# A change to a kernel

A Trainium2 kernel in Tile for eight cores. Each change is traced through the code before it is run; then its result is given, and at the end why.

## The inputs

From the reference program:

~~~python
kernel_name = 'mk_seq_postln_d1_jaxref_r4_0c1eed'
~~~

The reference program's inputs, by name, type and shape, before any split over the cores:

~~~text
L0_attn_x: bfloat16 [2, 2048, 256]
L0_attn_Wd: bfloat16 [256, 256]
L0_attn_bd: bfloat16 [256]
L0_attn_Wi: bfloat16 [256, 256]
L0_attn_bi: bfloat16 [256]
L0_attn_gamma: bfloat16 [256]
L0_attn_beta: bfloat16 [256]
L0_ffn_Wg: bfloat16 [8, 256]
L0_ffn_routing_bias: bfloat16 [8]
L0_ffn_W1: bfloat16 [8, 682, 256]
L0_ffn_W2: bfloat16 [8, 682, 256]
L0_ffn_W3: bfloat16 [8, 256, 682]
L0_ffn_Ws1: bfloat16 [682, 256]
L0_ffn_Ws2: bfloat16 [682, 256]
L0_ffn_Ws3: bfloat16 [256, 682]
~~~

## The kernel

This version passes the check below.

~~~python
import numpy as np
import concourse.bass as bass
from concourse import mybir
BF = mybir.dt.bfloat16
F32 = mybir.dt.float32
ALU = mybir.AluOpType
ACT = mybir.ActivationFunctionType
X = mybir.AxisListType.X
H = 682
D = 256
REM = H - 640
EPS = 1e-5
C8 = ("core_a", "core_b", "hbm")
GROUPS = [list(range(8))]
def input_shard_spec():
    return {
        "L0_attn_x": ("core_a", ("core_b", "hbm"), None),
        "L0_ffn_W1": (C8, None, None),
        "L0_ffn_W2": (C8, None, None),
        "L0_ffn_W3": (C8, None, None),
    }
SHARED = 8
def _tables():
    import ml_dtypes
    mask = np.zeros((8, 16), dtype=np.float32)
    for p in range(8):
        for r in range(8):
            mask[p, r] = float(r // 4 == p // 4 and r < p)
    mask[:, 8:16] = 1.0 - mask[:, 0:8]
    return mask
def kernel(tc, ins, outs):
    from contextlib import ExitStack
    with ExitStack() as st:
        eng = mybir.EngineType
        st.enter_context(tc.manual_schedule(engines={eng.PE, eng.Activation, eng.DVE, eng.Pool, eng.SP}))
        _body(tc, ins, outs, st)
def _body(tc, ins, outs, st):
    nc = tc.nc
    x = ins["L0_attn_x"]
    out = outs[0]
    mask_np = _tables()
    mask_d = nc.inline_tensor(mask_np, name="k_mask")
    sb = st.enter_context(tc.sbuf_pool(name="sb", bufs=1))
    wk = st.enter_context(tc.sbuf_pool(name="wk", bufs=4))
    ps = st.enter_context(tc.psum_pool(name="ps", bufs=4))
    pm_ = st.enter_context(tc.psum_pool(name="pm", bufs=2))
    py = st.enter_context(tc.psum_pool(name="py", bufs=2))
    ident = sb.tile([128, 128], BF, name="ident")
    wT = sb.tile([9, 512], BF, name="wT")
    dr = st.enter_context(tc.tile_pool(name="dr", bufs=1, space=bass.MemoryType.DRAM))
    wT_d = dr.tile([9, 512], BF, name="wT_d")
    wB = sb.tile([128, 3, 512], BF, name="wB")
    wX = sb.tile([128, 2, 128], BF, name="wX")
    mask = sb.tile([128, 16], F32, name="mask")
    xrow = sb.tile([128, 4, D], BF, name="xrow")
    wd = sb.tile([128, 2, D], BF, name="wd")
    wi = sb.tile([128, 2, D], BF, name="wi")
    bd = sb.tile([128, 2], BF, name="bd")
    bi = sb.tile([128, D], BF, name="bi")
    rb = sb.tile([128, 8], BF, name="rb")
    gam = sb.tile([128, D], BF, name="gam")
    bet = sb.tile([128, D], BF, name="bet")
    wgn = sb.tile([8, D], BF, name="wgn")
    wgT = sb.tile([128, 2, 8], BF, name="wgT")
    w1s = sb.tile([128, 6, D], BF, name="w1s")
    w2s = sb.tile([128, 6, D], BF, name="w2s")
    w3s = sb.tile([128, 2, H], BF, name="w3s")
    w1o = sb.tile([128, 6, D], BF, name="w1o")
    w2o = sb.tile([128, 6, D], BF, name="w2o")
    w3o = sb.tile([128, 2, H], BF, name="w3o")
    stage = sb.tile([128, 5, 768], BF, name="stage")
    stage_s = sb.tile([128, 5, 768], BF, name="stage_s")
    stage_r = sb.tile([128, 6, REM], BF, name="stage_r")
    recv = [sb.tile([128, 8, 768], BF, name=f"recv{c}") for c in range(5)]
    recv_r = sb.tile([128, 9, 6, REM], BF, name="recv_r")
    wrem = sb.tile([128, 6, 384], BF, name="wrem")
    warm = sb.tile([128, 512], BF, name="warm")
    cs = sb.tile([128, 4], F32, name="cs")
    crecv = sb.tile([128, 8, 4], F32, name="crecv")
    w3rem = sb.tile([126, 3, D], BF, name="w3rem")
    orow = sb.tile([128, 4, D], BF, name="orow")
    obuf = [sb.tile([128, 8, D], BF, name=f"obuf{i}") for i in range(4)]
    zero = sb.tile([128, 512], F32, name="zero")
    def load(q, dst, src):
        q.dma_start(out=dst, in_=src)
    def rows(a):
        return a[0:640, :].rearrange("(t p) d -> p t d", p=128)
    def bcast(a):
        return a.unsqueeze(0).to_broadcast([128, D])
    own = [ins["L0_ffn_W1"][0], ins["L0_ffn_W2"][0], ins["L0_ffn_W3"][0]]
    shr = [ins["L0_ffn_Ws1"][:, :], ins["L0_ffn_Ws2"][:, :], ins["L0_ffn_Ws3"][:, :]]
    nc.vector.memset(bi[:], 0.0)
    nc.vector.memset(warm[:], 1.0)
    xv = x[0].rearrange("(t p) d -> p t d", p=128)
    load(nc.sync, xrow[:, 0:2, :], xv[:, 0:2, :])
    load(nc.scalar, xrow[:, 2:4, :], xv[:, 2:4, :])
    nc.scalar.preload_act_table(ACT.Sigmoid)
    load(nc.sync, wd[:], ins["L0_attn_Wd"][:].rearrange("(k p) e -> p k e", p=128))
    load(nc.sync, wi[:], ins["L0_attn_Wi"][:].rearrange("(k p) e -> p k e", p=128))
    load(nc.scalar, bd[:], ins["L0_attn_bd"][:].rearrange("(k p) -> p k", p=128))
    load(nc.sync, w1o[:, 0:5, :], rows(own[0]))
    load(nc.sync, w2o[:, 0:5, :], rows(own[1]))
    load(nc.sync, w3o[:], own[2].rearrange("(k p) h -> p k h", p=128))
    load(nc.sync, w1s[:, 0:5, :], rows(shr[0]))
    load(nc.sync, w2s[:, 0:5, :], rows(shr[1]))
    pid = nc.sync.partition_id()
    load(nc.sync, mask[:], mask_d[bass.ds(pid, 1), :].to_broadcast([128, 16]))
    load(nc.sync, wgn[:], ins["L0_ffn_Wg"][:, :])
    load(nc.sync, gam[:], bcast(ins["L0_attn_gamma"][:]))
    load(nc.sync, bet[:], bcast(ins["L0_attn_beta"][:]))
    load(nc.sync, rb[:], ins["L0_ffn_routing_bias"][:].unsqueeze(0).to_broadcast([128, 8]))
    def late_loads():
        load(nc.sync, w3s[:], shr[2].rearrange("(k p) h -> p k h", p=128))
        for w, a in ((w1o, own[0]), (w2o, own[1]), (w1s, shr[0]), (w2s, shr[1])):
            load(nc.sync, w[0:REM, 5, :], a[640:H, :])
    nc.gpsimd.memset(ident[:], 1.0)
    nc.gpsimd.affine_select(
        ident[:], ident[:], pattern=[[-1, 128]], compare_op=ALU.is_equal, fill=0.0, base=0, channel_multiplier=1
    )
    load(nc.gpsimd, bi[0:1, :], ins["L0_attn_bi"][:].unsqueeze(0))
    nc.gpsimd.memset(zero[:], 0.0)
    nc.gpsimd.memset(wrem[:, :, 378:384], 0.0)
    for w in (w1o, w2o, w1s, w2s):
        nc.vector.memset(w[:, 5, :], 0.0)
    pq = [sb.tile([128, 2, 192], F32, name=f"pq{i}") for i in range(2)]
    for v in pq:
        nc.gpsimd.memset(v[:, :, 0:64], 1.0)
    nhalf = sb.tile([128, 1], F32, name="nhalf")
    nc.vector.memset(nhalf[:], -0.5)
    eps_t = sb.tile([128, 1], F32, name="eps_t")
    nc.vector.memset(eps_t[:], EPS)
    cc = st.enter_context(
        tc.collective(
            replica_groups=GROUPS,
            shared_outs=[
                crecv[:],
                *[r[:] for r in recv],
                recv_r[:, 0:8],
                *[o[:] for o in obuf],
            ],
            sems=12,
        )
    )
    s_carry, s_w, s_r, s_o = cc.sems[0], cc.sems[1:6], cc.sems[6:7], cc.sems[7:12]
    def warm_up(n):
        pw = pm_.tile([128, 512], F32, name="pwarm", tag="m")
        for _ in range(n):
            nc.tensor.matmul(pw[:], warm[:, 0:128], warm[:], start=True, stop=True)
    warm_up(3)
    xT = sb.tile([128, 2, 512], BF, name="xT")
    xpt = [ps.tile([128, 2, 256], BF, name="pt", tag="h") for _ in range(2)]
    pd = [py.tile([128, 2, 256], F32, name="pd", tag="y") for _ in range(2)]
    bdf = sb.tile([128, 2], F32, name="bdf")
    dec = sb.tile([128, 2, 512], F32, name="dec")
    hl = sb.tile([128, 2, 512], BF, name="hl")
    pp = sb.tile([128, 2, 512], BF, name="pp")
    for h in range(2):
        for k in range(2):
            for i in range(2):
                nc.tensor.transpose(
                    xpt[h][:, k, i * 128 : (i + 1) * 128], xrow[:, 2 * h + i, k * 128 : (k + 1) * 128], ident[:]
                )
        for k in range(2):
            nc.vector.tensor_copy(xT[:, k, 256 * h : 256 * h + 256], xpt[h][:, k, :])
    xb = sb.tile([128, 4, D], F32, name="xb")
    for t in (0, 2):
        nc.scalar.mul(xb[:, t : t + 2, :], xrow[:, t : t + 2, :], 2.0)
    nc.scalar.copy(bdf[:], bd[:])
    def proj(w, p, m, h, start):
        for k in range(2):
            nc.tensor.matmul(
                p,
                w[:, k, m * 128 : (m + 1) * 128],
                xT[:, k, 256 * h : 256 * h + 256],
                start=start and k == 0,
                stop=k == 1,
            )
    pi = {}
    dec2 = sb.tile([128, 2, 256], F32, name="dec2")
    dec4 = sb.tile([128, 2, 192], F32, name="dec4")
    def make_xb(t0):
        v = xb[:, t0 : t0 + 2, :]
        nc.gpsimd.tensor_tensor(v, v, bet[:].unsqueeze(1).to_broadcast([128, 2, D]), ALU.add)
    def halves(h):
        return slice(256 * h, 256 * h + 256)
    def scan(dst, m, h, data, ident_el, op):
        init = ident_el if h == 0 else dst[:, m, 255:256]
        nc.vector.tensor_tensor_scan(dst[:, m, halves(h)], dec[:, m, halves(h)], data, init, ALU.mult, op)
    for h in range(2):
        for m in range(2):
            p = pi[m, h] = ps.tile([128, 512], F32, name="pi", tag="h")[:, 0:256]
            proj(wd, pd[m][:, h, :], m, h, True)
            nc.scalar.activation(dec[:, m, halves(h)], pd[m][:, h, :], ACT.Sigmoid, bias=bdf[:, m : m + 1])
            nc.tensor.matmul(p, bi[:, m * 128 : (m + 1) * 128], warm[:, 0:256], start=True, stop=False)
            proj(wi, p, m, h, False)
            scan(hl, m, h, p, 0.0, ALU.add)
            d = dec[:, m, halves(h)]
            whole = (m, h) == (0, 1)
            d2 = dec4[:, 0, 64:192] if whole else dec2[:, m, 128 * h : 128 * h + 128]
            nc.gpsimd.tensor_tensor(d2, d[:, 0:128], d[:, 128:256], ALU.mult)
            if not whole:
                nc.gpsimd.tensor_tensor(dec4[:, m, 64 * h : 64 * h + 64], d2[:, 0:64], d2[:, 64:128], ALU.mult)
    def transpose_rem(w1, w2, w3, dst):
        pt = pm_.tile([128, 4, REM], F32, name="pwr", tag="m")
        for i, w in enumerate((w1, w2)):
            for k in range(2):
                nc.tensor.matmul(
                    pt[:, 2 * i + k, :], w[:, 5, k * 128 : (k + 1) * 128], ident[:, 0:REM],
                    start=(i == 0 and k == 0), stop=True, skip_group_check=True,
                )
        nc.scalar.copy(dst[:, 0:4, :], pt[:])
        nc.scalar.copy(dst[:, 4:6, :], w3[:, :, 640:H])
    def transpose_w12(c, w1, w2, pt):
        for i, w in enumerate((w1, w2)):
            for k in range(2):
                nc.tensor.transpose(
                    pt[:, (2 * i + k) * 128 : (2 * i + k + 1) * 128], w[:, c, k * 128 : (k + 1) * 128], ident[:]
                )
    def transpose_w3(c, w3, pt):
        for k in range(2):
            nc.tensor.transpose(pt[:, k * 128 : (k + 1) * 128], w3[:, k, c * 128 : (c + 1) * 128], ident[:])
    pw = {}
    def transpose_own(c):
        pw[c] = ps.tile([128, 768], BF, name="pw", tag="h")
        transpose_w12(c, w1o, w2o, pw[c])
        transpose_w3(c, w3o, pw[c][:, 512:768])
    def stage_own(c, a=0, b=768):
        nc.scalar.copy(stage[:, c, a:b], pw[c][:, a:b])
    def transpose_shared(c):
        pt = pm_.tile([128, 512], BF, name="pws", tag="m")
        transpose_w12(c, w1s, w2s, pt)
        nc.scalar.copy(stage_s[:, c, 0:512], pt[:])
    def transpose_shared_w3(c0, c1, copy, pool=(ps, "h")):
        pt = pool[0].tile([128, c1 - c0, 256], BF, name="pws3", tag=pool[1])
        for c in range(c0, c1):
            transpose_w3(c, w3s, pt[:, c - c0, :])
        copy(stage_s[:, c0:c1, 512:768], pt[:])
    transpose_own(0)
    stage_own(0)
    nc.gpsimd.tensor_copy(cs[:, 2:4], hl[:, :, 511])
    for m, n in ((0, 192), (1, 128)):
        nc.vector.tensor_reduce(cs[:, m : m + 1], dec4[:, m, 0:n], X, ALU.mult)
    inc = cc.remote_dma_broadcast_einops(
        crecv[:], cs[:], remote_sem=s_carry, repeat="R p f -> S p R f"
    )
    cc.wait_inc(s_carry, inc, acquire=[crecv[:]])
    nc.gpsimd.tensor_copy(w3s[0:1, 0, 0:4], cs[0:1, :])
    late_loads()
    def scan_pp(m, a, b):
        init = 1.0 if a == 0 else pp[:, m, a - 1 : a]
        nc.vector.tensor_tensor_scan(pp[:, m, a:b], dec[:, m, a:b], zero[:, a:b], init, ALU.mult, ALU.add)
    scan_pp(0, 0, 256)
    scan_pp(1, 0, 256)
    scan_pp(0, 256, 384)
    def send_chunk(c):
        inc = cc.remote_dma_broadcast_einops(recv[c][:], stage[:, c, :], remote_sem=s_w[c], repeat="R p f -> S p R f")
        cc.wait_inc(s_w[c], inc, acquire=[recv[c][:]])
    send_chunk(0)
    def step(i, a, dst):
        nc.gpsimd.tensor_tensor(dst, a[:, :, 64:192], a[:, :, 64 - 2**i : 192 - 2**i], ALU.mult)
    nc.gpsimd.tensor_copy(pq[1][:, :, 64:65], dec[:, :, 384:385])
    nc.gpsimd.tensor_tensor(pq[1][:, :, 65:192], dec[:, :, 385:512], dec[:, :, 384:511], ALU.mult)
    for i in range(1, 6):
        step(i, pq[i % 2], pq[1 - i % 2][:, :, 64:192])
        if i == 1:
            make_xb(0)
    nc.scalar.preload_act_table(ACT.Abs_reciprocal_sqrt)
    transpose_own(1)
    stage_own(1)
    send_chunk(1)
    def send_rem():
        inc = cc.remote_dma_broadcast_einops(
            recv_r[:, 0:8].rearrange("p r j f -> p r (j f)"),
            stage_r[:].rearrange("p j f -> p (j f)"),
            remote_sem=s_r[0],
            repeat="R p f -> S p R f",
        )
        cc.wait_inc(s_r[0], inc, acquire=[recv_r[:, 0:8]])
    pst = [py.tile([128, 2, D], F32, name="pst", tag="y") for _ in range(2)]
    def states(t, src, rhs, first, last):
        for m in range(2):
            nc.tensor.matmul(
                pst[t // 2][:, t % 2, m * 128 : (m + 1) * 128],
                src[:, m, t * 128 : (t + 1) * 128],
                rhs[m],
                start=(first and t % 2 == 0 and m == 0),
                stop=last,
                skip_group_check=True,
            )
    for t in range(4):
        states(t, hl, [ident[:], ident[:]], True, False)
    warm_up(4)
    pg = pm_.tile([128, 2, 8], BF, name="pg", tag="m")
    for k in range(2):
        nc.tensor.transpose(pg[:, k, :], wgn[:, k * 128 : (k + 1) * 128], ident[0:8, 0:8])
    nc.scalar.copy(wgT[:], pg[:])
    transpose_own(2)
    stage_own(2)
    send_chunk(2)
    transpose_own(3)
    transpose_shared(0)
    transpose_shared(1)
    pmk = sb.tile([128, 8, 2], F32, name="pmk")
    hm = sb.tile([128, 8, 2], F32, name="hm")
    mb, mi = (mask[:, i : i + 8].unsqueeze(2).to_broadcast([128, 8, 2]) for i in (0, 8))
    nc.vector.tensor_tensor(pmk[:], crecv[:, :, 0:2], mi, ALU.max)
    nc.vector.tensor_tensor(hm[:], crecv[:, :, 2:4], mb, ALU.mult)
    car = sb.tile([128, 2, 8], F32, name="car")
    for m in range(2):
        nc.vector.tensor_tensor_scan(car[:, m, :], pmk[:, :, m], hm[:, :, m], 0.0, ALU.mult, ALU.add)
    dcar = [sb.tile([128, 128], BF, name=f"dcar{m}") for m in range(2)]
    for m in range(2):
        nc.vector.tensor_scalar(dcar[m][:], ident[:], car[:, m, 7:8], None, ALU.mult)
    def carried(t):
        states(t, pp, [dcar[0][:], dcar[1][:]], False, True)
    carried(0)
    scan_pp(1, 256, 384)
    f = pp[:, :, 383:384].to_broadcast([128, 2, 64])
    nc.gpsimd.tensor_tensor(pq[0][:, :, 64:128], pq[0][:, :, 64:128], f, ALU.mult)
    step(6, pq[0], pp[:, :, 384:512])
    make_xb(2)
    def make_wrem():
        nc.gpsimd.tensor_copy(
            wrem[:, :, 0:378].rearrange("p j (e f) -> p j e f", e=9), recv_r[:].rearrange("p e j f -> p j e f")
        )
    x1 = [sb.tile([128, D], BF, name=f"x1_{t}") for t in range(4)]
    x1T = [sb.tile([128, 2, 128], BF, name=f"x1T{t}") for t in range(4)]
    S = [dict() for _ in range(4)]
    def stats(src):
        stt = wk.tile([128, 6], F32, name="stt")
        mv = wk.tile([128, 2], F32, name="mv", bufs=8)
        nc.vector.bn_stats(stt[:], src)
        nc.vector.bn_aggr(mv[:], stt[:])
        return mv
    def rstd(mv, eng):
        rs = wk.tile([128, 1], F32, name="rs", bufs=8)
        eng.tensor_scalar(rs[:], mv[:, 1:2], EPS, None, ALU.add)
        nc.gpsimd.tensor_tensor(rs[:], rs[:], nhalf[:], ALU.pow)
        return rs
    def rstd_act(mv):
        rs = wk.tile([128, 1], F32, name="rs", bufs=8)
        nc.scalar.activation(rs[:], mv[:, 1:2], ACT.Abs_reciprocal_sqrt, bias=eps_t[:])
        return rs
    def neg_mean(mv, rs, eng):
        nm = wk.tile([128, 1], F32, name="nm", bufs=8)
        eng.tensor_scalar(nm[:], mv[:, 0:1], -1.0, None, ALU.mult)
        eng.tensor_tensor(nm[:], nm[:], rs[:], ALU.mult)
        return nm
    def pst_of(t):
        return pst[t // 2][:, t % 2, :]
    def stats_a(key, t, src):
        stt = wk.tile([128, 6], F32, name="stt")
        nc.vector.bn_stats(stt[:], src)
        S[t][key] = stt
    def stats_b(key, t):
        mv = wk.tile([128, 2], F32, name="mv", bufs=8)
        nc.vector.bn_aggr(mv[:], S[t][key][:])
        S[t][key] = mv
    def stats_c(key, t, eng=nc.vector):
        mv = S[t][key]
        S[t][key] = mv, (rstd_act(mv) if eng == "act" else rstd(mv, eng))
    def lnBa(t):
        stats_a("st1", t, pst_of(t))
    def lnBb(t):
        stats_b("st1", t)
    def lnBc(t, eng=nc.vector):
        stats_c("st1", t, eng)
    def lnEa(t):
        stats_a("st2", t, S[t]["r1"][:])
    def lnEb(t):
        stats_b("st2", t)
    def lnEc(t, eng=nc.vector):
        stats_c("st2", t, eng)
    def lnC(t):
        t1 = wk.tile([128, D], F32, name="t1")
        nc.vector.scalar_tensor_tensor(t1[:], pst_of(t), S[t]["st1"][0][:, 0:1], gam[:], ALU.subtract, ALU.mult)
        S[t]["t1"] = t1
    def lnD(t):
        r1 = wk.tile([128, D], F32, name="r1")
        nc.vector.scalar_tensor_tensor(r1[:], S[t]["t1"][:], S[t]["st1"][1][:], xb[:, t, :], ALU.mult, ALU.add)
        S[t]["r1"] = r1
    def lnBbcN(t):
        mv = wk.tile([128, 2, 2], F32, name="mv2")
        rs = wk.tile([128, 2], F32, name="rs2")
        nm = wk.tile([128, 2], F32, name="nm2")
        for i in range(2):
            nc.vector.bn_aggr(mv[:, i, :], S[t + i]["st1"][:])
        nc.gpsimd.tensor_scalar(rs[:], mv[:, :, 1], EPS, None, ALU.add)
        nc.gpsimd.tensor_tensor(rs[:], rs[:], nhalf[:].to_broadcast([128, 2]), ALU.pow)
        nc.gpsimd.tensor_scalar(nm[:], mv[:, :, 0], -1.0, None, ALU.mult)
        nc.gpsimd.tensor_tensor(nm[:], nm[:], rs[:], ALU.mult)
        for i in range(2):
            S[t + i]["rs1"], S[t + i]["nm1"] = rs[:, i : i + 1], nm[:, i : i + 1]
    def lnCD(t):
        rs, nm = S[t]["rs1"], S[t]["nm1"]
        r1 = wk.tile([128, D], F32, name="r1")
        nc.scalar.activation(r1[:], pst_of(t), ACT.Identity, bias=nm, scale=rs)
        S[t]["r1"] = r1
    def lnCD2(t):
        r1 = S[t]["r1"]
        nc.gpsimd.tensor_tensor(r1[:], r1[:], gam[:], ALU.mult)
        nc.gpsimd.tensor_tensor(r1[:], r1[:], xb[:, t, :], ALU.add)
    def lnE(t, eng=nc.vector):
        mv = stats(S[t]["r1"][:])
        S[t]["st2"] = mv, rstd(mv, eng)
    def lnF(t):
        mv, rs = S[t]["st2"]
        nc.vector.tensor_scalar(x1[t][:], S[t]["r1"][:], mv[:, 0:1], rs[:], ALU.subtract, ALU.mult)
    def lnEcN(t):
        lnEc(t, nc.gpsimd)
        S[t]["nm2"] = neg_mean(*S[t]["st2"], nc.gpsimd)
    def lnF_act(t):
        rs, nm = S[t]["st2"][1], S[t]["nm2"]
        nc.scalar.activation(x1[t][:], S[t]["r1"][:], ACT.Identity, bias=nm[:], scale=rs[:])
    def lnG(t):
        pxt = pm_.tile([128, 2, 128], BF, name="pxt", tag="m")
        for k in range(2):
            nc.tensor.transpose(pxt[:, k, :], x1[t][:, k * 128 : (k + 1) * 128], ident[:])
        S[t]["pxt"] = pxt
    def lnH(t, copy=nc.scalar.copy):
        copy(x1T[t][:], S[t]["pxt"][:])
    def lnFGH_halves(t, mid):
        mv, rs = S[t]["st2"]
        c = [slice(k * 128, k * 128 + 128) for k in range(2)]
        for k in range(2):
            nc.vector.tensor_scalar(
                x1[t][:, c[k]], S[t]["r1"][:, c[k]], mv[:, 0:1], rs[:], ALU.subtract, ALU.mult
            )
        mid()
        for k in range(2):
            pxt = pm_.tile([128, 128], BF, name="pxh", tag="m")
            nc.tensor.transpose(pxt[:], x1[t][:, c[k]], ident[:])
            nc.vector.tensor_copy(x1T[t][:, k, :], pxt[:])
    w8 = sb.tile([128, 4, 8], F32, name="w8")
    R = [None] * 4
    def router0(t0, n):
        r = {}
        pgate = pm_.tile([128, n, 8], F32, name="pgate", tag="m")
        for i in range(n):
            for k in range(2):
                nc.tensor.matmul(
                    pgate[:, i, :], x1T[t0 + i][:, k, :], wgT[:, k, :], start=(i == 0 and k == 0), stop=(k == 1),
                    skip_group_check=True,
                )
        r["gs"] = wk.tile([128, n, 8], F32, name="gs")
        nc.vector.tensor_tensor(r["gs"][:], pgate[:], rb[:].unsqueeze(1).to_broadcast([128, n, 8]), ALU.add)
        for nm, sh, dt in (("mx", 8, F32), ("msk", 8, F32), ("ex", 8, F32), ("den", 8, F32), ("sm", 1, F32), ("w9", 9, BF)):
            r[nm] = wk.tile([128, n, sh], dt, name=nm)
        nc.gpsimd.memset(r["w9"][:, :, 8:9], 1.0)
        R[t0] = r
    def router_ops(t0, n):
        r = R[t0]
        gs, mx, msk, ex, den, sm = (r[k] for k in ("gs", "mx", "msk", "ex", "den", "sm"))
        wt = w8[:, t0 : t0 + n, :]
        def bc(v):
            return v.to_broadcast([128, n, 8])
        V = nc.vector
        return [
            lambda: [V.max(mx[:, i, :], gs[:, i, :]) for i in range(n)],
            lambda: V.tensor_tensor(msk[:], gs[:], bc(mx[:, :, 3:4]), ALU.is_ge),
            lambda: V.tensor_tensor(gs[:], gs[:], bc(mx[:, :, 0:1]), ALU.subtract),
            lambda: nc.scalar.activation(ex[:], gs[:], ACT.Tanh, scale=0.5),
            lambda: V.tensor_scalar(den[:], ex[:], -1.0, 1.0, ALU.mult, ALU.add),
            lambda: V.reciprocal(den[:], den[:]),
            lambda: V.scalar_tensor_tensor(ex[:], ex[:], 1.0, den[:], ALU.add, ALU.mult),
            lambda: V.tensor_tensor(ex[:], ex[:], msk[:], ALU.mult),
            lambda: V.tensor_reduce(sm[:, :, 0], ex[:], X, ALU.add),
            lambda: V.reciprocal(sm[:], sm[:]),
            lambda: V.tensor_tensor(wt, ex[:], bc(sm[:]), ALU.mult),
            lambda: nc.gpsimd.tensor_copy(r["w9"][:, :, 0:8], wt),
        ]
    def router3(t0, n):
        pwt = pm_.tile([9, n * 128], BF, name="pwt", tag="m")
        for i in range(n):
            nc.tensor.transpose(pwt[:, i * 128 : (i + 1) * 128], R[t0]["w9"][:, i, :], ident[:])
        nc.scalar.copy(wT[:, t0 * 128 : (t0 + n) * 128], pwt[:])
    def make_wB():
        load(nc.sync, wT_d[:], wT[:])
        for e in range(9):
            load(nc.sync, wB[42 * (e % 3) : 42 * (e % 3 + 1), e // 3, :], wT_d[e : e + 1, :].to_broadcast([42, 512]))
        for i in range(2):
            load(nc.sync, wX[:, i, :], wT_d[6 + i : 7 + i, 384:512].to_broadcast([128, 128]))
    xw = [sb.tile([128, 2, 128], BF, name=f"xw{i}") for i in range(2)]
    def make_xw():
        for i in range(2):
            w = wX[:, i, :].unsqueeze(1).to_broadcast([128, 2, 128])
            nc.gpsimd.tensor_tensor(xw[i][:], x1T[3][:], w, ALU.mult)
    def make_w3rem():
        p3 = pm_.tile([126, 3, D], BF, name="p3", tag="m")
        for i in range(3):
            for k in range(2):
                nc.tensor.transpose(
                    p3[:, i, k * 128 : (k + 1) * 128], wrem[:, 4 + k, 126 * i : 126 * (i + 1)], ident[:]
                )
        nc.scalar.copy(w3rem[:], p3[:])
    acc = [sb.tile([128, D], F32, name=f"acc{t}") for t in range(4)]
    accp = sb.tile([128, D], F32, name="accp")
    ycur = [None]
    def lhs(c, e, j):
        if c == 5:
            return wrem[:, j, 126 * e : 126 * e + 128]
        if e == SHARED:
            return stage_s[:, c, j * 128 : (j + 1) * 128]
        return recv[c][:, e, j * 128 : (j + 1) * 128]
    def up_mm(g, mid={}, pool=(ps, "h")):
        t, tiles = g
        n = 128 * len(tiles)
        hh = [pool[0].tile([128, 512], F32, name=f"{pool[1]}h{i}", tag=pool[1]) for i in range(2)]
        for i in range(2):
            for k in range(2):
                for q, (c, e, _, _) in enumerate(tiles):
                    nc.tensor.matmul(
                        hh[i][:, q * 128 : (q + 1) * 128],
                        lhs(c, e, 2 * i + k),
                        xw[e - 6][:, k, :] if (t, i) == (3, 1) and e in (6, 7) else x1T[t][:, k, :],
                        start=(q == 0 and k == 0),
                        stop=(k == 1),
                        skip_group_check=True,
                    )
                if (i, k) in mid:
                    mid[i, k]()
        return hh
    def up(g, mid={}, pool=(ps, "h"), hh=None):
        t, tiles = g
        n = 128 * len(tiles)
        hh = hh or up_mm(g, mid, pool)
        s = wk.tile([128, 512], BF, name="s")
        nc.scalar.activation(s[:, 0:n], hh[0][:, 0:n], ACT.Silu)
        a = wk.tile([128, 512], BF, name="a", bufs=10)
        nc.vector.tensor_tensor(a[:, 0:n], hh[1][:, 0:n], s[:, 0:n], ALU.mult)
        if tiles[-1][0] == 5:
            q = [tl[0] for tl in tiles].index(5)
            v = a[:, q * 128 : n].rearrange("p (i f) -> p i f", i=3)
            nc.vector.tensor_tensor(v, v, wB[:, :, t * 128 : (t + 1) * 128], ALU.mult)
        return a
    def combine(t, e, y):
        if e == "fin":
            return
        if isinstance(e, tuple):
            e, first = e
            tmp = accp if first else wk.tile([128, D], F32, name="tmp")
            nc.scalar.activation(tmp[:], y, ACT.Copy, scale=w8[:, t, e : e + 1])
            if not first:
                nc.gpsimd.tensor_tensor(accp[:], accp[:], tmp[:], ALU.add)
        elif e == "init":
            nc.vector.tensor_tensor(acc[t][:], y, x1[t][:], ALU.add)
        elif e == "add":
            nc.vector.tensor_tensor(acc[t][:], y, acc[t][:], ALU.add)
        else:
            nc.vector.scalar_tensor_tensor(acc[t][:], y, w8[:, t, e : e + 1], acc[t][:], ALU.mult, ALU.add)
    def down(g, a):
        t, tiles = g
        for q, (c, e, first, last) in enumerate(tiles):
            n = 126 if c == 5 else 128
            if first:
                ycur[0] = py.tile([128, 512], F32, name="y", tag="y")
            y = ycur[0][:, 0:D]
            if c == 5:
                rhs = w3rem[:, e, :]
            elif e == SHARED:
                rhs = stage_s[:, c, 512:768]
            else:
                rhs = recv[c][:, e, 512:768]
            nc.tensor.matmul(y, a[0:n, q * 128 : (q + 1) * 128], rhs, start=first, stop=last not in (None, "fin"))
            if last is not None:
                combine(t, last, y)
    def unit(tiles, key):
        return [(c, e, i == 0, key if i == len(tiles) - 1 else None) for i, (c, e) in enumerate(tiles)]
    def fours(t, tiles):
        assert len(tiles) % 4 == 0
        return [(t, tiles[i : i + 4]) for i in range(0, len(tiles), 4)]
    S4 = unit([(c, SHARED) for c in range(4)], "init")
    SR = unit([(4, SHARED), (5, 0), (5, 1), (5, 2)], "add")
    def experts(chunks):
        return [x for e in range(8) for x in unit([(c, e) for c in chunks], e)]
    hi = sb.tile([128, D], BF, name="hi")
    lo = sb.tile([128, D], BF, name="lo")
    def split_acc():
        nc.gpsimd.tensor_copy(hi[:], acc[3][:])
        nc.gpsimd.tensor_tensor(lo[:], acc[3][:], hi[:], ALU.subtract)
    def add_acc(v):
        nc.tensor.matmul(ycur[0][:, 0:D], ident[:], v[:], start=False, stop=v is lo)
    def total(t):
        return ycur[0][:, 0:D] if t == 3 else acc[t][:]
    def fin1(t, eng=nc.gpsimd):
        mv = stats(total(t))
        S[t]["st3"] = mv, (rstd_act(mv) if eng == "act" else rstd(mv, eng))
    ov = out[:, :, :].rearrange("b s d -> (b s) d").rearrange("(r t p) d -> t p r d", r=8, t=4, p=128)
    def fin2(t, parts=1):
        mv, rs = S[t]["st3"]
        if t == 3:
            rb3 = rs[:].to_broadcast([128, D])
            nc.vector.scalar_tensor_tensor(orow[:, t, :], total(t), mv[:, 0:1], rb3, ALU.subtract, ALU.mult)
            return
        nc.vector.tensor_scalar(orow[:, t, :], total(t), mv[:, 0:1], rs[:], ALU.subtract, ALU.mult)
        cc.remote_dma_broadcast_einops(obuf[t][:], orow[:, t, :], remote_sem=s_o[0], repeat="R p f -> S p R f")
    def write_first():
        cc.wait_inc(s_o[0], 48, acquire=[o[:] for o in obuf[0:3]])
        for t in range(3):
            n = 64 if t == 2 else 128
            for h in range(0, 128, n):
                p = slice(h, h + n)
                nc.sync.dma_start(out=ov[t][p], in_=obuf[t][p])
    def write_last(parts):
        t = 3
        for q in range(parts):
            p = slice(q * 128 // parts, (q + 1) * 128 // parts)
            inc = cc.remote_dma_broadcast_einops(
                obuf[t][p], orow[p, t, :], remote_sem=s_o[1 + q], repeat="R p f -> S p R f"
            )
            cc.wait_inc(s_o[1 + q], inc, acquire=[obuf[t][p]])
            nc.sync.dma_start(out=ov[t][p], in_=obuf[t][p])
    hooks = {}
    def at(i, f, *a):
        hooks.setdefault(i, []).append((f, a))
    def s4(t):
        return [(t, S4)]
    def sr(t):
        return [(t, SR)]
    lnBa(0)
    lnBb(0)
    lnBc(0, "act")
    lnC(0)
    transpose_shared(2)
    transpose_shared(3)
    stage_own(3, 0, 512)
    transpose_own(4)
    carried(1)
    warm_up(3)
    carried(2)
    lnD(0)
    lnEa(0)
    lnEb(0)
    lnEc(0, "act")
    lnBa(1)
    stage_own(3, 512)
    send_chunk(3)
    stage_own(4)
    def lnB1():
        lnBb(1)
        lnBc(1, "act")
        nc.scalar.preload_act_table(ACT.Silu)
    lnFGH_halves(0, lnB1)
    lnC(1)
    lnD(1)
    lnEa(1)
    hh0 = up_mm(s4(0)[0], {(0, 0): lambda: router0(0, 1)})
    carried(3)
    r0 = router_ops(0, 1)
    lnEb(1)
    r0[0]()
    lnEc(1)
    LO, HI = (0, 1, 2, 3), (4, 5, 6, 7)
    def q4(c, es):
        return (0, [(c, e, False, None) for e in es])
    groups = [
        *s4(0), q4(0, LO), q4(0, HI), *s4(1), q4(1, LO), q4(1, HI), q4(2, HI), q4(2, LO),
        *s4(2), q4(3, LO), *s4(3), q4(4, LO), q4(3, HI), q4(4, HI),
    ]
    acts = {}
    NQ = len(groups)
    def down_unit(e, chunks, pool=None):
        if e >= 4 and pool is not None or (e, chunks) in ((3, T3), (7, T2), (1, P2)):
            y = pm_.tile([128, 512], F32, name="ym", tag="m")[:, 0:D]
        else:
            y = py.tile([128, 512], F32, name="y", tag="y")[:, 0:D]
        for i, c in enumerate(chunks):
            a = acts[c, e // 4]
            q = e % 4
            nc.tensor.matmul(
                y, a[:, q * 128 : (q + 1) * 128], recv[c][:, e, 512:768], start=i == 0, stop=i == len(chunks) - 1
            )
        combine(0, e if pool is None else (e, pool), y)
    def up_q(i):
        t, tiles = groups[i]
        a = up(groups[i], mids.get(i, {}), hh=hh0 if i == 0 else None)
        if tiles[0][1] == SHARED:
            acts["s", t] = groups[i], a
        else:
            acts[tiles[0][0], tiles[0][1] // 4] = a
    def down_s(t):
        down(*acts["s", t])
    P2, P3 = (0, 1), (0, 1, 2)
    T2, T3 = (3, 4), (2, 3, 4)
    downs = {
        2: [(down_s, 0)],
        5: [(down_s, 1), (down_unit, 0, P2)],
        6: [(down_unit, 1, P2), (lnEa, 3), (down_unit, 2, P2), (lnEb, 3), (lnEcN, 3)],
        7: [(down_unit, 3, P2)],
        8: [(down_unit, 4, P3), (down_unit, 5, P3, True)],
        9: [(down_s, 2), (down_unit, 6, P3)],
        10: [(down_unit, 7, P3, False)],
        11: [(down_s, 3)],
        12: [(down_unit, 0, T3), (down_unit, 1, T3, False)],
        13: [(down_unit, 2, T3), (down_unit, 3, T3, False)],
        14: [(down_unit, 4, T2), (down_unit, 5, T2, False), (down_unit, 6, T2)],
        15: [(down_unit, 7, T2)],
    }
    mids = {2: {(0, 1): lambda: (lnG(1), lnH(1))}, 7: {(0, 1): lambda: (lnG(2), lnH(2))}, 9: {(0, 1): lambda: (lnG(3), lnH(3))}}
    up_q(0)
    r0[1]()
    r0[2]()
    lnF(1)
    lnBa(2)
    transpose_shared_w3(0, 2, nc.scalar.copy)
    transpose_shared_w3(2, 4, nc.scalar.copy, (pm_, "m"))
    r0[3]()
    lnBa(3)
    lnBbcN(2)
    up_q(1)
    for f in r0[4:7]:
        f()
    def more():
        for f in r0[7:9]:
            f()
    def more2():
        for f in r0[9:]:
            f()
    def late_rem():
        transpose_rem(w1o, w2o, w3o, stage_r)
        transpose_rem(w1s, w2s, w3s, recv_r[:, SHARED])
    at(2, more)
    at(3, lnCD, 2)
    at(3, lnCD2, 2)
    at(3, lnCD, 3)
    at(3, send_chunk, 4)
    at(3, more2)
    at(4, transpose_shared, 4)
    at(4, lnEa, 2)
    at(4, lnEb, 2)
    at(4, lnEcN, 2)
    at(5, lnCD2, 3)
    at(6, lnF_act, 2)
    at(5, transpose_shared_w3, 4, 5, nc.scalar.copy, (pm_, "m"))
    at(8, lnF_act, 3)
    at(9, late_rem)
    at(9, send_rem)
    at(10, router0, 1, 3)
    for i in range(6):
        at(10 + i, lambda i=i: [f() for f in router_ops(1, 3)[2 * i : 2 * i + 2]])
    at(16, router3, 0, 1)
    at(16, router3, 1, 3)
    at(16, make_wB)
    at(11, nc.gpsimd.memset, wB[:], 0.0)
    at(30, make_xw)
    at(13, make_wrem)
    at(len(groups) + 4, lambda: nc.gpsimd.tensor_tensor(acc[0][:], acc[0][:], accp[:], ALU.add))
    for t in range(1, 4):
        n = len(groups)
        at(n + 1 + 5 * (t == 2), fin1, t - 1) if t > 1 else None
        at(n + 2 + 5 * (t == 2), fin2, t - 1) if t > 1 else None
        at(n + 3, write_first) if t == 3 else None
        if t == 2:
            groups += sr(2) + sr(3)
        tiles = experts(range(5))
        if t == 3:
            tiles[30:] = unit([(c, e) for e in (6, 7) for c in range(5)], "fin")
        groups += fours(t, tiles)
        if t == 3:
            _, last = groups.pop()
            groups += [(t, last[:2]), (t, last[2:3]), (t, last[3:])]
        if t == 1:
            at(len(groups) - 1, make_w3rem)
            groups += sr(0) + sr(1)
            at(len(groups) + 3, fin1, 0)
            at(len(groups) + 4, fin2, 0)
    pend = []
    for i, g in enumerate(groups):
        if i < 2:
            continue
        if i < NQ:
            up_q(i)
        else:
            pend.append((g, up(g, pool=(pm_, "m") if i == len(groups) - 1 else (ps, "h"))))
        for f, a in hooks.get(i, []):
            f(*a)
        for f, *a in downs.get(i, []):
            f(*a)
        if len(pend) > 1 and i < len(groups) - 3:
            down(*pend.pop(0))
        if i == len(groups) - 4:
            split_acc()
    down(*pend.pop(0))
    down(*pend.pop(0))
    add_acc(hi)
    down(*pend.pop(0))
    nc.scalar.preload_act_table(ACT.Abs_reciprocal_sqrt)
    down(*pend.pop(0))
    add_acc(lo)
    fin1(3, "act")
    fin2(3)
    write_last(4)
~~~

## The check

Each version is built for the chip and then run in the instruction-level simulator with its race detector on. The run must end, and the outputs must be finite and agree with the reference within bounds. A version can fail by a data race, a semaphore race, a deadlock, NaN or inf, wrong values, a read of memory that it has not written, or a refusal by the build. The simulator fills memory that was never written with NaN and refuses most reads of bytes that still belong to an earlier tile. Tile gives a tile its slot at its first write; tiles of one tag take their slots in the order in which the code first writes them, while other ready work may be reordered; a deadlock over slots is found when the kernel is built.

## Change 1, to the kernel above

~~~diff
--- before.py
+++ after.py
@@ -70,10 +70,12 @@
     w3o = sb.tile([128, 2, H], BF, name="w3o")
     stage = sb.tile([128, 5, 768], BF, name="stage")
     stage_s = sb.tile([128, 5, 768], BF, name="stage_s")
-    stage_r = sb.tile([128, 6, REM], BF, name="stage_r")
+    stage_r = sb.tile([128, 4, REM], BF, name="stage_r")
+    stage_r3 = sb.tile([REM, D], BF, name="stage_r3")
+    recv_r3 = sb.tile([REM, 8, D], BF, name="recv_r3")
     recv = [sb.tile([128, 8, 768], BF, name=f"recv{c}") for c in range(5)]
-    recv_r = sb.tile([128, 9, 6, REM], BF, name="recv_r")
-    wrem = sb.tile([128, 6, 384], BF, name="wrem")
+    recv_r = sb.tile([128, 9, 4, REM], BF, name="recv_r")
+    wrem = sb.tile([128, 4, 384], BF, name="wrem")
     warm = sb.tile([128, 512], BF, name="warm")
     cs = sb.tile([128, 4], F32, name="cs")
     crecv = sb.tile([128, 8, 4], F32, name="crecv")
@@ -136,6 +138,7 @@
                 crecv[:],
                 *[r[:] for r in recv],
                 recv_r[:, 0:8],
+                recv_r3[:],
                 *[o[:] for o in obuf],
             ],
             sems=12,
@@ -200,7 +203,7 @@
             nc.gpsimd.tensor_tensor(d2, d[:, 0:128], d[:, 128:256], ALU.mult)
             if not whole:
                 nc.gpsimd.tensor_tensor(dec4[:, m, 64 * h : 64 * h + 64], d2[:, 0:64], d2[:, 64:128], ALU.mult)
-    def transpose_rem(w1, w2, w3, dst):
+    def transpose_rem(w1, w2, dst):
         pt = pm_.tile([128, 4, REM], F32, name="pwr", tag="m")
         for i, w in enumerate((w1, w2)):
             for k in range(2):
@@ -208,8 +211,7 @@
                     pt[:, 2 * i + k, :], w[:, 5, k * 128 : (k + 1) * 128], ident[:, 0:REM],
                     start=(i == 0 and k == 0), stop=True, skip_group_check=True,
                 )
-        nc.scalar.copy(dst[:, 0:4, :], pt[:])
-        nc.scalar.copy(dst[:, 4:6, :], w3[:, :, 640:H])
+        nc.scalar.copy(dst[:], pt[:])
     def transpose_w12(c, w1, w2, pt):
         for i, w in enumerate((w1, w2)):
             for k in range(2):
@@ -275,7 +277,10 @@
             remote_sem=s_r[0],
             repeat="R p f -> S p R f",
         )
-        cc.wait_inc(s_r[0], inc, acquire=[recv_r[:, 0:8]])
+        inc += cc.remote_dma_broadcast_einops(
+            recv_r3[:], stage_r3[:], remote_sem=s_r[0], repeat="R p f -> S p R f"
+        )
+        cc.wait_inc(s_r[0], inc, acquire=[recv_r[:, 0:8], recv_r3[:]])
     pst = [py.tile([128, 2, D], F32, name="pst", tag="y") for _ in range(2)]
     def states(t, src, rhs, first, last):
         for m in range(2):
@@ -485,14 +490,15 @@
         for i in range(2):
             w = wX[:, i, :].unsqueeze(1).to_broadcast([128, 2, 128])
             nc.gpsimd.tensor_tensor(xw[i][:], x1T[3][:], w, ALU.mult)
+    def load_rem3():
+        nc.gpsimd.tensor_copy(stage_r3[0:1, 0:4], recv[4][0:1, 7, 0:4])
+        nc.gpsimd.tensor_copy(w3rem[64:126, 2, 0:4], recv[4][64:126, 7, 0:4])
+        for dst, a in ((stage_r3[:], own[2]), (w3rem[84:126, 2, :], shr[2])):
+            load(nc.sync, dst, a[:, 640:H].rearrange("d h -> h d"))
     def make_w3rem():
-        p3 = pm_.tile([126, 3, D], BF, name="p3", tag="m")
         for i in range(3):
-            for k in range(2):
-                nc.tensor.transpose(
-                    p3[:, i, k * 128 : (k + 1) * 128], wrem[:, 4 + k, 126 * i : 126 * (i + 1)], ident[:]
-                )
-        nc.scalar.copy(w3rem[:], p3[:])
+            n = 2 if i == 2 else 3
+            load(nc.sync, w3rem[42 * i : 42 * i + 42, 0:n, :], recv_r3[:, i::3, :])
     acc = [sb.tile([128, D], F32, name=f"acc{t}") for t in range(4)]
     accp = sb.tile([128, D], F32, name="accp")
     ycur = [None]
@@ -717,8 +723,8 @@
         for f in r0[9:]:
             f()
     def late_rem():
-        transpose_rem(w1o, w2o, w3o, stage_r)
-        transpose_rem(w1s, w2s, w3s, recv_r[:, SHARED])
+        transpose_rem(w1o, w2o, stage_r)
+        transpose_rem(w1s, w2s, recv_r[:, SHARED])
     at(2, more)
     at(3, lnCD, 2)
     at(3, lnCD2, 2)
@@ -734,7 +740,8 @@
     at(5, transpose_shared_w3, 4, 5, nc.scalar.copy, (pm_, "m"))
     at(8, lnF_act, 3)
     at(9, late_rem)
-    at(9, send_rem)
+    at(13, load_rem3)
+    at(20, send_rem)
     at(10, router0, 1, 3)
     for i in range(6):
         at(10 + i, lambda i=i: [f() for f in router_ops(1, 3)[2 * i : 2 * i + 2]])
@@ -743,7 +750,7 @@
     at(16, make_wB)
     at(11, nc.gpsimd.memset, wB[:], 0.0)
     at(30, make_xw)
-    at(13, make_wrem)
+    at(22, make_wrem)
     at(len(groups) + 4, lambda: nc.gpsimd.tensor_tensor(acc[0][:], acc[0][:], accp[:], ALU.add))
     for t in range(1, 4):
         n = len(groups)
@@ -760,7 +767,7 @@
             _, last = groups.pop()
             groups += [(t, last[:2]), (t, last[2:3]), (t, last[3:])]
         if t == 1:
-            at(len(groups) - 1, make_w3rem)
+            at(23, make_w3rem)
             groups += sr(0) + sr(1)
             at(len(groups) + 3, fin1, 0)
             at(len(groups) + 4, fin2, 0)
~~~

### Trace

1. The hunks in order.
 - Tiles: `stage_r` goes to [128,4,42], `recv_r` to [128,9,4,42], `wrem` to [128,4,384]. New tiles are `stage_r3` [42,256] and `recv_r3` [42,8,256].
 - `shared_outs` gains `recv_r3[:]`.
 - `transpose_rem` loses the W3 argument and its W3 copy.
 - `send_rem` issues a second broadcast on `s_r[0]`, and its wait covers both.
 - `load_rem3` is new: two Pool copies, then two element-strided DMA loads from DRAM.
 - `make_w3rem` becomes three SBUF-to-SBUF loads. The PSUM tile `p3` (tag "m"), six transposes and one ScalarE copy go.
 - `late_rem` calls follow the new signature.
 - Hooks: `load_rem3` at 13, `send_rem` 9 to 20, `make_wrem` 13 to 22, `make_w3rem` written as 23.

2. Shapes of the shrunk tiles. The reader of `wrem` is `lhs`: `wrem[:, j, 126 * e : 126 * e + 128]` with `j = 2 * i + k`, so j is 0..3. For e = 2 the columns are 252..379, inside 384, and 378..383 are zeroed by `memset(wrem[:, :, 378:384], 0.0)`. The old planes 4 and 5 were read only by the removed transposes. `make_wrem` rearranges `recv_r` and `wrem` by names, with 9*42 = 378 and j = 4 on both sides. `dst[:]` is [128,4,42], equal to `pt`. These shapes close.

3. Group numbers. The initial list has s4(0), two q4, s4(1), four q4, s4(2), q4, s4(3), three q4: 14 entries, so NQ = 14. For t = 1, 40 tiles make 10 groups, and the length is 24. The old `len(groups) - 1` was therefore 23, the same as the new constant. `sr(0)` and `sr(1)` are groups 24 and 25. Hooks of group i run after `up` of i.

4. Do the remainders exist before group 24? `up(24)` reads `wrem`, written by the Pool copy at hook 22. That copy reads `recv_r`, whose rows 0..7 are acquired in `send_rem` at 20 and whose row 8 is written by `late_rem` at 9. `wB` is loaded at 16. `down` of group 24 comes after `up(25)`, since `pend` holds one, and `w3rem` is written at 23. Every writer precedes its reader in the code, and Tile derives the waits from that.

5. Does the new `w3rem` have the old layout? Old: row r of plane i was column 126*i + r of `wrem`, i.e. expert 3*i + r//42, hidden row 640 + r%42. So expert e belongs at partitions 42*(e%3), plane e//3; `wB` uses the same map.
 New, i = 0: `recv_r3[:, 0::3, :]` is experts 0,3,6 into rows 0..41, planes 0..2. i = 1: experts 1,4,7 into rows 42..83, planes 0..2. i = 2: experts 2,5 into rows 84..125, planes 0..1, with n = 2. Slice counts are 3, 3, 2 as the destinations need. Plane 2 of rows 84..125 is the shared expert, loaded by `w3rem[84:126, 2, :]` from `shr[2]`. All 126*3*256 elements are covered once.

6. Values of the transposed load. `own[2]` is [256,682], given `w3o` is loaded by `"(k p) h -> p k h"`. `a[:, 640:H].rearrange("d h -> h d")` is [42,256], matching `stage_r3[:]` and rows 84..125. The removed path transposed the same numbers in bf16, so rounding is unchanged.

7. Is that DMA legal? Its source's last dim steps 682 elements. The Trainium skill's DMA page says a non-contiguous last dim lowers to one descriptor per element: 42*256 = 10752 in all. With 42 partitions k = 14, so 768 per engine plus one, below 65,535. It is a plain DMA, not an X-bar transpose, so the corruption and hang rules for transposes next to remote writes do not apply. The `bd` load, `"(k p) -> p k"`, is also strided in its last dim and is built. Whether the builder bounds the size of such a load is not printed.

8. The Pool copies in `load_rem3`. `stage_r3[0:1, 0:4]` reads `recv[4][0:1, 7, 0:4]`. Chunk 4 is sent at hook 3, and its arrival is acquired there. Both are SBUF bf16 on partition 0. The second copy covers partitions 64..125 in both operands, starting on a quadrant, 62 rows, no PSUM. Does junk remain? `stage_r3[0,0:4]` is overwritten by the load of the whole tile. In `w3rem` plane 2, rows 84..125 are overwritten by the shared load and rows 64..83 by the i = 1 load at 23. Each DMA overlaps bytes the copy wrote earlier, which is a write-after-write dependency; that is the evident purpose, delaying the loads until chunk 4 is in. Junk does not survive.

9. Can Pool or SP stall for ever at 13? Pool waits for chunk 4 from all cores. Each core issues that at 3, from `stage` filled by `stage_own(4)` earlier. `up_q(11)`, q4(4, LO), already needs `recv[4]` on every core. For their data the loads on SP wait on Pool only. At 16 `make_wB` needs `wT`, built from Pool's `w9` copies at or before hook 15, themselves behind no peer's send later than chunk 4's. At 20 the send waits for `stage_r3`. At 23 SP waits for peers' broadcasts, which depend on nothing past each peer's hook 20. No cycle appears.

10. The broadcast pair. `stage_r3` is read at 20 after the DMA that wrote it at 13. `inc` becomes the sum of two returns, and one wait asks for the total before acquiring `recv_r[:, 0:8]` and `recv_r3[:]`. Could part of one transfer satisfy it? Not if each return is its full count, because the sum needs every increment. `write_first` uses the same form: three sends on `s_o[0]` and 48. `s_r[0]` has no other wait. No semaphore race results.

11. The destination of the second broadcast. `recv_r3[:]` is in `shared_outs`, and nothing local writes it before the acquire. Its first readers are the loads at 23, after the wait. The shape [42,8,256] fits `"R p f -> S p R f"` with source [42,256]. Other sends use 128 or 32 partitions; 42 is new. Whether the helper demands an even split is left out of the printed lines, and the Trainium skill states no such rule for it, so this stays an open risk of a refusal.

12. PSUM. Removing `p3` takes one tile out of tag "m" and leaves each other tile with its own reader. It removes one wait of PE on ScalarE. In `transpose_rem`, `pwr` is 4*42*4 = 672 bytes, one bank, with a single `start=True` first; still read by the ScalarE copy.

13. Space. Savings per partition are 168 + 1512 + 1536 = 3216 bytes. Additions are 512 + 4096 = 4608. Growth is 1392 bytes, small, so the tiles likely still fit; the sum is not taken here.

14. Weighing. Layout, first writers, hook order, counts and queue waits all close. The riskiest new access is the set of reads `recv_r3[:, i::3, :]`, closed by `cc.wait_inc(s_r[0], inc, acquire=[recv_r[:, 0:8], recv_r3[:]])` at 20 ahead of 23. What remains is a possible builder refusal of the 42-partition broadcast or the element-wise load, which no printed line supports. The forecast is that the version passes.

Verdict before the run: it passes the check (chance of passing: 77 in 100).

### Result

The version passed the check.

## Why change 1 passed

A near version read memory that it had not written, or went out of bounds:

~~~text
concourse.bass_interp.WorkerFailure: Worker process crashed during simulation: 1 (exit code 1), 2 (exit code 1), 3 (exit code 1), 4 (exit code 1), 5 (exit code 1), 6 (exit code 1), 7 (exit code 1), 8 (exit code 1)
Worker 1 raised RuntimeError: Attempt to read data for sbuf tensor wrem_146 (id: 38) accessed memory that's uninitialized
(The other workers' errors are in this exception's `raised`, and on stderr.)
~~~

From that version to this one:

~~~diff
--- before.py
+++ after.py
@@ -741,6 +741,6 @@
     at(8, lnF_act, 3)
     at(9, late_rem)
-    at(16, load_rem3)
-    at(28, send_rem)
+    at(13, load_rem3)
+    at(20, send_rem)
     at(10, router0, 1, 3)
     for i in range(6):
@@ -751,5 +751,5 @@
     at(11, nc.gpsimd.memset, wB[:], 0.0)
     at(30, make_xw)
-    at(29, make_wrem)
+    at(22, make_wrem)
     at(len(groups) + 4, lambda: nc.gpsimd.tensor_tensor(acc[0][:], acc[0][:], accp[:], ALU.add))
     for t in range(1, 4):
@@ -768,5 +768,5 @@
             groups += [(t, last[:2]), (t, last[2:3]), (t, last[3:])]
         if t == 1:
-            at(31, make_w3rem)
+            at(23, make_w3rem)
             groups += sr(0) + sr(1)
             at(len(groups) + 3, fin1, 0)
~~~

The place that could most easily break is the order of `make_wrem`, `make_w3rem` and their first readers. The code decides it. The `groups` list starts with 14 entries, the ten groups of t = 1 bring it to 24, and `groups += sr(0) + sr(1)` makes groups 24 and 25 the first readers of remainder tiles. `up` runs before a group's hooks, so `wrem` must be filled by a hook of group 23 or earlier. `at(22, make_wrem)` does that, after `at(20, send_rem)` has declared the arrival of `recv_r` and `recv_r3`. `at(23, make_w3rem)` fills `w3rem` before the down matmuls of group 24, which follow `up` of group 25.

The near version had `at(29, make_wrem)`. `up` of group 24 then read `wrem[:, j, 126 * e : 126 * e + 128]` while only columns 378 to 383 had been set, by the memset. The message names `wrem` but not the reader; the only instructions that read `wrem` are the matmuls that take it through `lhs`, and those of group 24 come first. `at(31, make_w3rem)` was late too, and with `at(28, send_rem)` moving `make_wrem` alone would have put its copy ahead of the send (not run).

The two sends on `s_r[0]` are covered by the summed `inc`, and `acquire=` names both buffers.

On a chip. No chip run of this version is shown, and a pass in the simulator leaves that open.

The trace in hindsight. The forecast was right. Step 4 decided it, with the group numbers of step 3: writers at 20, 22 and 23, first readers in groups 24 and 25. One step is false. Step 12 says removing `p3` "leaves each other tile with its own reader"; the `pwarm` tiles of `warm_up` also use tag "m" and no instruction reads them. The result settles for the check the doubts left in steps 7 and 11: the build takes the element-strided load and the 42-partition broadcast. Step 11 rested on the helper's unprinted lines.

To carry over. When a fill is moved to a numbered hook, count the group list to the first reader and check that the send, the fill and the reader still follow in that order, remembering that a group's `up` runs before its own hooks.
